# A change to a kernel

A Trainium2 kernel in Tile for eight cores. Each change is traced through the code before it is run; then its result is given, and at the end why.

## The inputs

From the reference program:

~~~python
kernel_name = 'mk_vit_tower_d1_tok_img768_r4_cad461'
~~~

The reference program's inputs, by name, type and shape, before any split over the cores:

~~~text
x: bfloat16 [64, 3, 96, 96]
L0_tok_ln1_g: bfloat16 [768]
L0_tok_ln1_b: bfloat16 [768]
L0_tok_W_lin: bfloat16 [768, 192]
L0_tok_b_lin: bfloat16 [192]
L0_tok_ln2_g: bfloat16 [192]
L0_tok_ln2_b: bfloat16 [192]
L0_tok_pos_embedding: bfloat16 [1, 37, 192]
L0_tok_cls_token: bfloat16 [1, 1, 192]
L0_attn_Wq: bfloat16 [192, 512]
L0_attn_Wk: bfloat16 [192, 512]
L0_attn_Wv: bfloat16 [192, 768]
L0_attn_Wrk: bfloat16 [32, 512]
L0_attn_r_w_bias: bfloat16 [8, 64]
L0_attn_r_r_bias: bfloat16 [8, 64]
L0_attn_Wo: bfloat16 [768, 192]
L0_attn_bo: bfloat16 [192]
L0_ffn_Wg: bfloat16 [192, 8]
L0_ffn_W1: bfloat16 [8, 192, 768]
L0_ffn_b1: bfloat16 [8, 768]
L0_ffn_W2: bfloat16 [8, 768, 192]
L0_ffn_b2: bfloat16 [8, 192]
~~~

## The kernel

This version passes the check below. Lines that stand in the diff are not repeated here, as marked.

~~~python
import numpy as np
import concourse.bass as bass
from concourse import mybir
f32 = mybir.dt.float32
bf16 = mybir.dt.bfloat16
u32 = mybir.dt.uint32
Act = mybir.ActivationFunctionType
Alu = mybir.AluOpType
AX = mybir.AxisListType
NB, T, D = 8, 37, 192
NT = NB * T
GRP = [(0, 3), (3, 3), (6, 2)]
CAP = int(1.25 * 64 * T * 2 / 8)
NREL = 2 * T - 1
def input_shard_spec():
    return {"x": (("core_a", "core_b", "hbm"), None, None, None)}
def _consts():
    import ml_dtypes
    n37 = np.arange(111) % T
    cb = np.zeros((128, 128 + 4 * 111 + NREL), np.float32)
    cb[:, :128] = np.eye(128)
    o = 128
    cb[n37, o + np.arange(111)] = 1.0
    cb[37, o:o + 111] = (n37 == 0)
    cb[38, o:o + 111] = (n37 != 0)
    o += 111
    cb[40, o:o + 111] = (n37 != 0)
    o += 111
    cb[39, o:o + 111] = 1.0
    o += 111
    cb[41, o:o + 111] = 1.0
    o += 111
    pos = np.arange(-T + 1, T, dtype=np.float32)
    pr = np.exp(np.log(T + 1) / 16).astype(np.float32)
    cw = pr ** np.arange(1, 17, dtype=np.float32) - np.float32(1.0)
    emb = (cw[None] > np.abs(pos)[:, None]).astype(np.float32)
    pe = np.concatenate([emb, np.sign(pos)[:, None] * emb], -1)
    cb[:32, o:o + NREL] = pe.T
    dl = np.zeros((8, 8), np.float32)
    for p in range(8):
        dl[p, :p] = 2.0 ** -25
        dl[p, p] = -4.0
    return cb.astype(ml_dtypes.bfloat16), dl
def kernel(tc, ins, outs):
    nc = tc.nc
    out = outs[0]
    x = ins["x"]
    cb_np, dl_np = _consts()
    cb_d = nc.inline_tensor(cb_np, name="cb_const")
    dl_d = nc.inline_tensor(dl_np, name="dl_const")
    RP = 8 * NREL
    rd = nc.dram_tensor("rel_scratch", [4, 128, RP], bf16)
    nc.scalar.preload_act_table_set("natural_log_exp_and_others")
    from contextlib import ExitStack
    with ExitStack() as es:
# ... lines 56 to 62 stand in the diff
            return cp.tile(shape, dt, name=name)
        def mmt(shape, name, dt=f32):
            return pp.tile(shape, dt, name=name, tag="mm", bufs=8)
        XR = [pa.tile([96, ((nb - 1) * 18 + 6) * 96], bf16, name=f"xr{g}") for g, (b0, nb) in enumerate(GRP)]
        Wf = pa.tile([96, 22, D], bf16, name="wlin")
        Gl = persist([96, 22], bf16, "ln1g")
        Bl = persist([96, 22], bf16, "ln1b")
        cb = persist([128, 128 + 4 * 111 + NREL], bf16, "cb")
        ROWS = persist([42, D], bf16, "rows")
        Wq = persist([96, 2, 512], bf16, "wq")
        Wk = persist([96, 2, 512], bf16, "wk_")
        Wv = persist([96, 2, 768], bf16, "wv")
        Wo = persist([96, 8, D], bf16, "wo")
        Wrk = persist([32, 512], bf16, "wrk")
        rb = persist([128, 2, 4], bf16, "rb")
# ... lines 78 to 84 stand in the diff
            return bass.AP(base.tensor, base.offset + a * 24 * inner, [[inner, 3], [48 * inner, 16], [1, width * inner]])
        def xload(g, c, eng):
            b0, nb = GRP[g]
            rows = (nb - 1) * 18 + 6
            base = x[b0:b0 + 1]
            src = bass.AP(base.tensor, base.offset + c * 9216, [[96, 16], [1536, rows], [1, 96]])
            eng.dma_start(out=XR[g][c * 16:c * 16 + 16].rearrange("p (n w) -> p n w", w=96), in_=src)
        def xdup(g, eng):
            nb = GRP[g][1]
            def view(r, o):
                v = XR[g][r]
# ... lines 96 to 124 stand in the diff
        nc.gpsimd.dma_start(out=rb[:, 1], in_=ins["L0_attn_r_r_bias"][:].rearrange("(a c) k -> (c k) a", c=2))
        nc.gpsimd.dma_start(out=Wg[:], in_=ins["L0_ffn_Wg"][:].rearrange("(k p) n -> p k n", p=96))
        nc.gpsimd.dma_start(out=b2[:], in_=ins["L0_ffn_b2"][:, :])
# ... lines 128 to 137 stand in the diff
        ones = persist([128, 128], bf16, "ones")
        nc.vector.memset(ones[:], 1.0)
        epst = persist([128, 1], f32, "epst")
        nc.vector.memset(epst[:], 1e-5)
        XT = [pa.tile([96, 8, nb, T], bf16, name=f"xt{g}") for g, (b0, nb) in enumerate(GRP)]
        X2 = [pa.tile([96, 8, nb, T], bf16, name=f"x2{g}") for g, (b0, nb) in enumerate(GRP)]
        hnT = [persist([96, 2, nb, 64], bf16, f"hnT{g}") for g, (b0, nb) in enumerate(GRP)]
        Q2 = [persist([128, 4, nb, 64], bf16, f"q2{g}") for g, (b0, nb) in enumerate(GRP)]
        KZ = [persist([128, 4, nb, 2, T], bf16, f"kz{g}") for g, (b0, nb) in enumerate(GRP)]
        rkZ = persist([128, 4, 2, NREL], bf16, "rkz")
# ... lines 148 to 171 stand in the diff
        nc.gpsimd.tensor_copy(rbf[:], rb[:])
        dB = persist([128, 4], bf16, "dB")
        nc.gpsimd.tensor_tensor(out=dB[:], in0=rb[:, 0], in1=rb[:, 1], op=Alu.subtract)
        WgF = persist([96, 2, 8], f32, "wgf")
        nc.gpsimd.tensor_copy(WgF[:], Wg[:])
        b2f = persist([8, D], f32, "b2f")
        nc.gpsimd.tensor_copy(b2f[:], b2[:])
        iota = persist([128, NT], f32, "iota")
        nc.gpsimd.iota(iota[:], pattern=[[1, NT]], base=0, channel_multiplier=0, allow_small_or_imprecise_dtypes=True)
        tri = [persist([128, NT], bf16, f"tri{g}") for g in range(3)]
# ... lines 182 to 208 stand in the diff
        c_bc = persist([111, D], f32, "c_bc")
        PB = persist([111, D], f32, "pb")
        g2 = persist([111, D], f32, "g2")
# ... lines 212 to 235 stand in the diff
            v = XR[g][:]
            for hh in range(2):
                src = bass.AP(v.tensor, v.offset + 4 * hh, [list(v.ap[0]), [1, 4], [1728, nb], [16, 36]])
                if hh == 0:
# ... lines 240 to 277 stand in the diff
            for m in range(4):
# ... lines 279 to 297 stand in the diff
                for i in range(2):
                    g, bi = img(2 * j + i)
                    for mm in range(2):
                        m = u * 2 + mm
                        nc.tensor.matmul(ps[64 * i:64 * i + 64, mm], lhsT=Q2[g][:, m, bi, :], rhs=rkZ[:, m], start=True, stop=True)
                dst = RS[j][:, 4 * u:4 * u + 4, :].rearrange("p h r -> p (h r)")
                srcp = ps[:].rearrange("p a b r -> p (a b r)")
                if u == 0:
                    nc.scalar.copy(dst, srcp)
# ... lines 307 to 312 stand in the diff
                nc.sync.dma_start(out=RK[j][64 * i:64 * i + T], in_=sk)
        def attn(j):
            S = mmt([128, 8, T], "S")
            for i in range(2):
                r = slice(64 * i, 64 * i + 64)
                g, bi = img(2 * j + i)
                for m in range(4):
                    o = S[r, 2 * m:2 * m + 2, :]
# ... lines 321 to 454 stand in the diff
            c1 = wk.tile([128, NT], f32, name="c1")
            nc.vector.scalar_tensor_tensor(out=c1[:], in0=OW[:], scalar=PL[:, g, 8:9], in1=tri[g][:], op0=Alu.is_equal, op1=Alu.mult)
            nc.vector.scalar_tensor_tensor(out=C[24 + g][:], in0=OW[:], scalar=PL[:, g, 8:9], in1=c1[:], op0=Alu.is_lt, op1=Alu.add)
        Gv = G[:].rearrange("p r (a b) -> p r a b", b=9)
        nc.vector.tensor_copy(Mb[:, 0:24].rearrange("p (r a) e -> p r a e", a=3), Gv[:, :, :, 0:8])
        Ga = persist([128, 8, 3], f32, "Ga")
# ... lines 461 to 495 stand in the diff
                (recv,) = cc.sems
# ... lines 497 to 499 stand in the diff
~~~

## The check

Each version is built for the chip and then run in the instruction-level simulator with its race detector on. The run must end, and the outputs must be finite and agree with the reference within bounds. A version can fail by a data race, a semaphore race, a deadlock, NaN or inf, wrong values, a read of memory that it has not written, or a refusal by the build. The simulator fills memory that was never written with NaN and refuses most reads of bytes that still belong to an earlier tile. Tile gives a tile its slot at its first write; tiles of one tag take their slots in the order in which the code first writes them, while other ready work may be reordered; a deadlock over slots is found when the kernel is built.

## Change 1, to the kernel above

~~~diff
--- before.py
+++ after.py
@@ -56,7 +56,8 @@
         cp = es.enter_context(tc.sbuf_pool(name="cp", bufs=1))
         wk = es.enter_context(tc.sbuf_pool(name="wk", bufs=2))
         sm = es.enter_context(tc.sbuf_pool(name="sm", bufs=3))
-        pp = es.enter_context(tc.psum_pool(name="pp", bufs=8))
+        pp_cm = tc.psum_pool(name="pp", bufs=8)
+        pp = pp_cm.__enter__()
         pa_cm = tc.sbuf_pool(name="pa", bufs=1)
         pa = pa_cm.__enter__()
         def persist(shape, dt, name):
@@ -78,7 +79,7 @@
         Wg = persist([96, 2, 8], bf16, "wg")
         b2 = persist([8, D], bf16, "b2")
         delta = persist([128, 8], f32, "delta")
-        W1 = [persist([97, 2, 2, 768], bf16, f"w1_{e}") for e in range(4)]
+        W1 = persist([97, 8, 2, 768], bf16, "w1")
         W2 = [persist([128, 2, 3, 2, D], bf16, f"w2_{e}") for e in range(4)]
         def lin(key, a, width, inner):
             base = ins[key][0:1]
@@ -96,29 +97,32 @@
                 return bass.AP(v.tensor, v.offset + o, [list(v.ap[0]), [1728, nb], [1, 568]])
             eng.dma_start(out=view(slice(48, 96), 0), in_=view(slice(0, 48), 8))
         H0, H1 = slice(0, 48), slice(48, 96)
-        for c in range(3):
-            xload(0, c, nc.sync)
+        xload(0, 0, nc.sync)
+        xload(0, 1, nc.scalar)
+        xload(0, 2, nc.sync)
         nc.scalar.dma_start(out=Wf[H0], in_=lin("L0_tok_W_lin", 0, 22, D))
         nc.scalar.dma_start(out=Wf[H1], in_=lin("L0_tok_W_lin", 1, 22, D))
         nc.gpsimd.dma_start(out=Gl[H0], in_=lin("L0_tok_ln1_g", 0, 22, 1))
         nc.gpsimd.dma_start(out=Gl[H1], in_=lin("L0_tok_ln1_g", 1, 22, 1))
         nc.gpsimd.dma_start(out=Bl[H0], in_=lin("L0_tok_ln1_b", 0, 22, 1))
         nc.gpsimd.dma_start(out=Bl[H1], in_=lin("L0_tok_ln1_b", 1, 22, 1))
-        for c in range(3):
-            xload(1, c, nc.sync)
+        xload(1, 0, nc.sync)
+        xdup(0, nc.sync)
         nc.scalar.dma_start(out=cb[:], in_=cb_d[:, :])
+        xload(1, 1, nc.scalar)
+        xload(1, 2, nc.sync)
         nc.scalar.dma_start(out=Wrk[:], in_=ins["L0_attn_Wrk"][:, :])
-        xdup(0, nc.sync)
-        for c in range(3):
-            xload(2, c, nc.sync)
         nc.scalar.dma_start(out=ROWS[0:37], in_=ins["L0_tok_pos_embedding"][0, 0:T])
+        xload(2, 0, nc.scalar)
+        xload(2, 1, nc.sync)
+        xload(2, 2, nc.scalar)
+        xdup(1, nc.sync)
         nc.gpsimd.dma_start(out=ROWS[37:38], in_=ins["L0_tok_cls_token"][0])
         for i, key in ((38, "L0_tok_ln2_b"), (39, "L0_attn_bo"), (40, "L0_tok_ln2_g"), (41, "L0_tok_b_lin")):
             nc.gpsimd.dma_start(out=ROWS[i:i + 1], in_=ins[key][:].unsqueeze(0))
         nc.scalar.dma_start(out=Wq[:], in_=ins["L0_attn_Wq"][:].rearrange("(k p) n -> p k n", p=96))
-        xdup(1, nc.sync)
+        xdup(2, nc.sync)
         nc.sync.dma_start(out=Wk[:], in_=ins["L0_attn_Wk"][:].rearrange("(k p) n -> p k n", p=96))
-        xdup(2, nc.sync)
         nc.sync.dma_start(out=Wv[:], in_=ins["L0_attn_Wv"][:].rearrange("(k p) n -> p k n", p=96))
         nc.sync.dma_start(out=Wo[:], in_=ins["L0_attn_Wo"][:].rearrange("(h p) n -> p h n", p=96))
         nc.gpsimd.dma_start(out=rb[:, 0], in_=ins["L0_attn_r_w_bias"][:].rearrange("(a c) k -> (c k) a", c=2))
@@ -128,10 +132,8 @@
         pid = nc.gpsimd.partition_id()
         nc.gpsimd.dma_start(out=delta[:], in_=dl_d[bass.ds(pid, 1), :].broadcast_to([128, 8]))
         for e in range(4):
-            nc.gpsimd.dma_start(out=W1[e][0:96].rearrange("p e k n -> p (e k) n"), in_=ins["L0_ffn_W1"][2 * e:2 * e + 2].rearrange("e (k p) n -> p (e k) n", p=96))
-            nc.gpsimd.dma_start(out=W1[e][96:97, :, 0], in_=ins["L0_ffn_b1"][2 * e:2 * e + 2].unsqueeze(0))
-        for e in range(4):
-            nc.gpsimd.dma_start(out=W2[e][:].rearrange("p e k r n -> p (e k) (r n)"), in_=ins["L0_ffn_W2"][2 * e:2 * e + 2].rearrange("e (k p r) n -> p (e k) (r n)", p=128, r=2))
+            nc.gpsimd.dma_start(out=W1[0:96, 2 * e:2 * e + 2].rearrange("p e k n -> p (e k) n"), in_=ins["L0_ffn_W1"][2 * e:2 * e + 2].rearrange("e (k p) n -> p (e k) n", p=96))
+        nc.gpsimd.dma_start(out=W1[96:97, :, 0], in_=ins["L0_ffn_b1"][:, :].unsqueeze(0))
         identb = cb[:, 0:128]
         sel = [cb[0:42, 128 + 111 * i:128 + 111 * (i + 1)] for i in range(4)]
         peb = cb[0:32, 128 + 444:128 + 444 + NREL]
@@ -148,24 +150,24 @@
         RK = [persist([128, 8, T], bf16, f"rk{j}") for j in range(4)]
         PP = [persist([128, 8, 64], bf16, f"pp{j}") for j in range(4)]
         PL = persist([128, 3, 9], f32, "pl")
-        xT = [persist([97, 2, nb * T], bf16, f"xT{g}") for g, (b0, nb) in enumerate(GRP)]
+        xT = persist([97, 2, NT], bf16, "xT")
         GW = pa.tile([96, 8, D + 1], bf16, name="gw")
         for g in range(3):
             nc.vector.memset(XT[g][:, :, :, 0:1], 0.0)
+        nc.vector.memset(GW[:, :, D:D + 1], 1.0)
+        nc.vector.memset(rkZ[:], 0.0)
+        for g in range(3):
             nc.vector.memset(hnT[g][:, :, :, T:64], 0.0)
             nc.vector.memset(Q2[g][:, :, :, T:64], 0.0)
-        nc.vector.memset(GW[:, :, D:D + 1], 1.0)
-        nc.vector.memset(rkZ[:], 0.0)
         for g in range(3):
             nc.vector.memset(KZ[g][0:64, :, :, 1, :], 0.0)
             nc.vector.memset(KZ[g][64:128, :, :, 0, :], 0.0)
         for j in range(4):
-            nc.vector.memset(RK[j][32:64], 0.0)
-            nc.vector.memset(RK[j][96:128], 0.0)
-            nc.vector.memset(PP[j][:, :, T:64], 0.0)
-        nc.vector.memset(PL[:], 0.0)
-        for g in range(3):
-            nc.vector.memset(xT[g][96:97], 1.0)
+            nc.gpsimd.memset(RK[j][32:64], 0.0)
+            nc.gpsimd.memset(RK[j][96:128], 0.0)
+            nc.gpsimd.memset(PP[j][:, :, T:64], 0.0)
+        nc.gpsimd.memset(PL[:], 0.0)
+        nc.gpsimd.memset(xT[96:97], 1.0)
         identf = persist([128, 128], f32, "identf")
         nc.gpsimd.tensor_copy(identf[:], identb)
         rbf = persist([128, 2, 4], f32, "rbf")
@@ -182,27 +184,32 @@
         for g in range(3):
             nc.gpsimd.memset(tri[g][:], 1.0)
             nc.gpsimd.affine_select(out=tri[g][:], in_=tri[g][:], pattern=[[1, NT]], compare_op=Alu.is_gt, fill=0.0, base=-111 * g, channel_multiplier=-1)
-        Wj = bass.AP(Wf[:].tensor, Wf[:].offset, [list(Wf[:].ap[0]), [3 * D, 8], [1, D]])
-        Gj = bass.AP(Gl[:].tensor, Gl[:].offset, [list(Gl[:].ap[0]), [3, 8]])
-        nc.vector.tensor_tensor(out=GW[:, :, 0:D], in0=Wj, in1=Gj.unsqueeze(2).broadcast_to([96, 8, D]), op=Alu.mult)
+        Glf = persist([96, 22], f32, "glf")
+        nc.vector.tensor_copy(Glf[:], Gl[:])
+        for j in range(8):
+            if j % 2 == 0:
+                nc.vector.tensor_scalar(out=GW[:, j, 0:D], in0=Wf[:, 3 * j], scalar1=Glf[:, 3 * j:3 * j + 1], scalar2=None, op0=Alu.mult)
+            else:
+                nc.scalar.activation(GW[:, j, 0:D], Wf[:, 3 * j], Act.Copy, scale=Glf[:, 3 * j:3 * j + 1])
         def rstd_of(var_ap, n, tag):
-            l = sm.tile([128, 1], f32, name=f"ln_{tag}")
-            nc.scalar.activation(l[:n], var_ap, Act.Ln, bias=epst[:n])
             r = sm.tile([128, 1], f32, name=f"rs_{tag}")
-            nc.scalar.activation(r[:n], l[:n], Act.Exp, scale=-0.5)
+            nc.gpsimd.tensor_scalar(out=r[:n], in0=var_ap, scalar1=1e-5, scalar2=-0.5, op0=Alu.add, op1=Alu.pow)
             return r
         def lnstats(src, n, tag):
             st = sm.tile([128, 6], f32, name=f"bs_{tag}")
             nc.vector.bn_stats(out=st[:n], in_=src)
             mv = sm.tile([128, 2], f32, name=f"mv_{tag}")
+            yield
             nc.vector.bn_aggr(out=mv[:n], in_=st[:n])
+            yield
             r = rstd_of(mv[:n, 1:2], n, tag)
+            yield
             return mv, r
         h = [persist([111, D], f32, f"h{g}") for g in range(3)]
         hb = [persist([111, D], f32, f"hb{g}") for g in range(3)]
         h2 = [persist([111, D], f32, f"h2{g}") for g in range(3)]
         V = [persist([128, 384], bf16, f"v{b}") for b in range(NB)]
-        OT = [persist([96, 8, 2 * T], bf16, f"ot{j}") for j in range(4)]
+        OT = [persist([96, 8, nb * T], bf16, f"ot{g}") for g, (b0, nb) in enumerate(GRP)]
         RS = [persist([128, 8, NREL], bf16, f"rs{j}") for j in range(4)]
         gate = [persist([111, 8], f32, f"gate{g}") for g in range(3)]
         s_bc = persist([111, D], f32, "s_bc")
@@ -212,24 +219,42 @@
         bo = persist([111, D], f32, "bo")
         def img(b):
             return (0, b) if b < 3 else (1, b - 3) if b < 6 else (2, b - 6)
-        ps = mmt([128, 4, NREL], "ps_rk")
-        for m in range(4):
-            nc.tensor.matmul(ps[:, m], lhsT=Wrk[:, m * 128:(m + 1) * 128], rhs=peb, start=True, stop=True)
-        for c in range(2):
-            nc.vector.tensor_copy(rkZ[c * 64:c * 64 + 64, :, c, :], ps[c * 64:c * 64 + 64])
-        for i, dst in enumerate((PB, g2, bo)):
-            ps = mmt([111, D], "ps_row")
-            nc.tensor.matmul(ps[:], lhsT=sel[i], rhs=ROWS[:], start=True, stop=True)
-            nc.scalar.copy(dst[:], ps[:])
-        ps = mmt([111, D], "ps_c")
-        nc.tensor.matmul(ps[:], lhsT=sel[3], rhs=ROWS[:], start=True, stop=False)
-        for j in range(8):
-            nc.tensor.matmul(ps[:], lhsT=Bl[:, 3 * j:3 * j + 1].broadcast_to([96, 111]), rhs=Wf[:, 3 * j], start=False, stop=(j == 7))
-        nc.scalar.copy(c_bc[:], ps[:])
-        ps = mmt([111, D], "ps_s")
-        for j in range(8):
-            nc.tensor.matmul(ps[:], lhsT=ones[0:96, 0:111], rhs=GW[:, j, 0:D], start=(j == 0), stop=(j == 7))
-        nc.scalar.copy(s_bc[:], ps[:])
+        def drive(gens):
+            gens = list(gens)
+            while gens:
+                nxt = []
+                for gen in gens:
+                    try:
+                        next(gen)
+                        nxt.append(gen)
+                    except StopIteration:
+                        pass
+                gens = nxt
+        def delayed(gen, k):
+            for _ in range(k):
+                yield
+            yield from gen
+        def tables():
+            ps = mmt([128, 4, NREL], "ps_rk")
+            for m in range(4):
+                nc.tensor.matmul(ps[:, m], lhsT=Wrk[:, m * 128:(m + 1) * 128], rhs=peb, start=True, stop=True)
+            for c in range(2):
+                nc.vector.tensor_copy(rkZ[c * 64:c * 64 + 64, :, c, :], ps[c * 64:c * 64 + 64])
+        def rows_s():
+            ps = mmt([111, D], "ps_s")
+            for j in range(8):
+                nc.tensor.matmul(ps[:], lhsT=ones[0:96, 0:111], rhs=GW[:, j, 0:D], start=(j == 0), stop=(j == 7))
+            nc.scalar.copy(s_bc[:], ps[:])
+            ps = mmt([111, D], "ps_c")
+            nc.tensor.matmul(ps[:], lhsT=sel[3], rhs=ROWS[:], start=True, stop=False)
+            for j in range(8):
+                nc.tensor.matmul(ps[:], lhsT=Bl[:, 3 * j:3 * j + 1].broadcast_to([96, 111]), rhs=Wf[:, 3 * j], start=False, stop=(j == 7))
+            nc.scalar.copy(c_bc[:], ps[:])
+        def rows_b():
+            for i, dst in enumerate((PB, g2, bo)):
+                ps = mmt([111, D], "ps_row")
+                nc.tensor.matmul(ps[:], lhsT=sel[i], rhs=ROWS[:], start=True, stop=True)
+                nc.scalar.copy(dst[:], ps[:])
         def tok(g):
             b0, nb = GRP[g]
             n = nb * T
@@ -240,38 +265,53 @@
                     nc.vector.tensor_copy(XT[g][:, 0:4, :, 1:T], src)
                 else:
                     nc.scalar.copy(XT[g][:, 4:8, :, 1:T], src)
-            nc.scalar.activation(X2[g][:], XT[g][:], Act.Square)
+            nc.vector.tensor_tensor(out=X2[g][:, 0:4], in0=XT[g][:, 0:4], in1=XT[g][:, 0:4], op=Alu.mult)
+            nc.scalar.activation(X2[g][:, 4:8], XT[g][:, 4:8], Act.Square)
             ps = mmt([111, D + 4], "ps_tok")
             for j in range(8):
                 nc.tensor.matmul(ps[:n, 0:D + 1], lhsT=XT[g][:, j].rearrange("p b t -> p (b t)"), rhs=GW[:, j], start=(j == 0), stop=(j == 7))
             for j in range(8):
                 nc.tensor.matmul(ps[:n, D + 2:D + 3], lhsT=X2[g][:, j].rearrange("p b t -> p (b t)"), rhs=ones[0:96, 0:1], start=(j == 0), stop=(j == 7))
+            if g == 0:
+                rows_s()
+                rows_b()
+            yield
             mu = sm.tile([128, 1], f32, name="mu1")
             nc.vector.tensor_scalar(out=mu[:n], in0=ps[:n, D:D + 1], scalar1=1.0 / 768, scalar2=None, op0=Alu.mult)
+            yield
             mq = sm.tile([128, 1], f32, name="mq1")
             nc.vector.tensor_tensor(out=mq[:n], in0=mu[:n], in1=mu[:n], op=Alu.mult)
+            yield
             vr = sm.tile([128, 1], f32, name="vr1")
             nc.vector.scalar_tensor_tensor(out=vr[:n], in0=ps[:n, D + 2:D + 3], scalar=1.0 / 768, in1=mq[:n], op0=Alu.mult, op1=Alu.subtract)
+            yield
             rs = rstd_of(vr[:n], n, "l1")
+            yield
             nm = sm.tile([128, 1], f32, name="nm1")
             nc.vector.scalar_tensor_tensor(out=nm[:n], in0=mu[:n], scalar=-1.0, in1=rs[:n], op0=Alu.mult, op1=Alu.mult)
+            yield
             t1 = wk.tile([111, D], f32, name="t1")
             nc.vector.scalar_tensor_tensor(out=t1[:n], in0=s_bc[:n], scalar=nm[:n], in1=c_bc[:n], op0=Alu.mult, op1=Alu.add)
+            yield
             y = wk.tile([111, D], f32, name="y")
             nc.vector.scalar_tensor_tensor(out=y[:n], in0=ps[:n, 0:D], scalar=rs[:n], in1=t1[:n], op0=Alu.mult, op1=Alu.add)
-            mv, rs = lnstats(y[:n], n, "l2")
+            yield
+            mv, rs = yield from lnstats(y[:n], n, "l2")
             yn = wk.tile([111, D], f32, name="yn")
             nc.vector.scalar_tensor_tensor(out=yn[:n], in0=y[:n], scalar=mv[:n, 0:1], in1=g2[:n], op0=Alu.subtract, op1=Alu.mult)
+            yield
             nc.vector.scalar_tensor_tensor(out=h[g][:n], in0=yn[:n], scalar=rs[:n], in1=PB[:n], op0=Alu.mult, op1=Alu.add)
             nc.gpsimd.tensor_tensor(out=hb[g][:n], in0=h[g][:n], in1=bo[:n], op=Alu.add)
-            mv, rs = lnstats(h[g][:n], n, "l3")
+            yield
+            mv, rs = yield from lnstats(h[g][:n], n, "l3")
             hn = wk.tile([111, D], bf16, name="hn")
             nc.vector.tensor_scalar(out=hn[:n], in0=h[g][:n], scalar1=mv[:n, 0:1], scalar2=rs[:n], op0=Alu.subtract, op1=Alu.mult)
+            yield
             pt = mmt([96, 2, 128], "ps_hT", bf16)
             for k in range(2):
                 nc.tensor.transpose(pt[:, k, 0:n], hn[:n, k * 96:(k + 1) * 96], identb[:n, :n])
             nc.scalar.copy(hnT[g][:, :, :, 0:T], pt[:, :, 0:n].rearrange("p k (b t) -> p k b t", t=T))
-        def qkv(g):
+        def q_(g):
             b0, nb = GRP[g]
             n = nb * T
             ps = mmt([128, 4, n], "ps_q")
@@ -279,19 +319,27 @@
                 for k in range(2):
                     nc.tensor.matmul(ps[:, m], lhsT=Wq[:, k, m * 128:(m + 1) * 128], rhs=hnT[g][:, k, :, 0:T], start=(k == 0), stop=(k == 1))
             nc.vector.scalar_tensor_tensor(out=Q2[g][:, :, :, 0:T].rearrange("p m b t -> p (m b) t"), in0=ps[:].rearrange("p m (b t) -> p (m b) t", t=T), scalar=0.125, in1=rbf[:, 1, :].unsqueeze(2).broadcast_to([128, 4, n]), op0=Alu.mult, op1=Alu.add)
+        def k_(g):
+            b0, nb = GRP[g]
+            n = nb * T
             ps = mmt([128, 4, n], "ps_k")
             for m in range(4):
                 for k in range(2):
                     nc.tensor.matmul(ps[:, m], lhsT=Wk[:, k, m * 128:(m + 1) * 128], rhs=hnT[g][:, k, :, 0:T], start=(k == 0), stop=(k == 1))
             nc.scalar.copy(KZ[g][0:64, :, :, 0, :].rearrange("p m b t -> p (m b) t"), ps[0:64].rearrange("p m (b t) -> p (m b) t", t=T))
             nc.vector.tensor_copy(KZ[g][64:128, :, :, 1, :].rearrange("p m b t -> p (m b) t"), ps[64:128].rearrange("p m (b t) -> p (m b) t", t=T))
+        def v_(g):
+            b0, nb = GRP[g]
             for b in range(b0, b0 + nb):
                 ps = mmt([128, 4, 96], "ps_v")
                 for k in range(2):
                     for c in range(2):
                         wv = Wv[:, k, :].rearrange("p (a c v) -> p c a v", c=2, v=96)[:, c]
                         nc.tensor.matmul(ps[64 * c:64 * c + 64], lhsT=hnT[g][:, k, b - b0, :], rhs=wv, start=(k == 0), stop=(k == 1))
-                nc.scalar.copy(V[b][:], ps[:].rearrange("p a v -> p (a v)"))
+                if b % 3 == 2:
+                    nc.vector.tensor_copy(V[b][:], ps[:].rearrange("p a v -> p (a v)"))
+                else:
+                    nc.scalar.copy(V[b][:], ps[:].rearrange("p a v -> p (a v)"))
         def rel(j):
             for u in range(2):
                 ps = mmt([128, 2, 2, NREL], "ps_r")
@@ -307,6 +355,7 @@
                 else:
                     nc.vector.tensor_copy(dst, srcp)
             nc.sync.dma_start(out=rd[j], in_=RS[j][:].rearrange("p h r -> p (h r)"))
+        def rel_back(j):
             for i in range(2):
                 base = rd[j]
                 sk = bass.AP(base.tensor, base.offset + 64 * i * RP + T - 1, [[RP - 1, T], [NREL, 8], [1, T]])
@@ -321,134 +370,162 @@
                     nc.tensor.matmul(o, lhsT=Q2[g][:, m, bi, :], rhs=KZ[g][:, m, bi], start=(m == 0), stop=False, skip_group_check=True)
                     nc.tensor.matmul(o, lhsT=dB[:, m:m + 1].broadcast_to([128, 64]), rhs=KZ[g][:, m, bi], start=False, stop=False, skip_group_check=True)
                 nc.tensor.matmul(S[r], lhsT=identb[:, r], rhs=RK[j][:], start=False, stop=True, skip_group_check=True)
+            yield
             mx = sm.tile([128, 8], f32, name="mx")
             nc.vector.tensor_reduce(out=mx[:], in_=S[:], axis=AX.X, op=Alu.max)
+            yield
             sd = wk.tile([128, 8, T], f32, name="sd")
             nc.vector.tensor_tensor(out=sd[:], in0=S[:], in1=mx[:].unsqueeze(2).broadcast_to([128, 8, T]), op=Alu.subtract)
             ex = wk.tile([128, 8, T], f32, name="ex")
             nc.scalar.activation(ex[:], sd[:], Act.Exp)
+            yield
             su = sm.tile([128, 8], f32, name="su")
             nc.vector.tensor_reduce(out=su[:], in_=ex[:], axis=AX.X, op=Alu.add)
             ri = sm.tile([128, 8], f32, name="ri")
             nc.vector.reciprocal(ri[:], su[:])
             nc.gpsimd.tensor_tensor(out=PP[j][:, :, 0:T], in0=ex[:], in1=ri[:].unsqueeze(2).broadcast_to([128, 8, T]), op=Alu.mult)
+            yield
+            yield
             pt = mmt([128, 4, 128], "ptp", bf16)
             for m in range(4):
                 nc.tensor.transpose(pt[:, m], PP[j][:, 2 * m:2 * m + 2, :].rearrange("p a s -> p (a s)"), identb)
             PT = wk.tile([128, 8, T], bf16, name="PT")
             nc.scalar.copy(PT[:], pt[:].rearrange("p m (i t) -> p (m i) t", i=2)[:, :, 0:T])
+            yield
             for c in range(2):
                 po = mmt([96, 4, 2, T], f"po{c}")
                 for m in range(4):
                     for i in range(2):
                         nc.tensor.matmul(po[:, m, i], lhsT=V[2 * j + i][64 * c:64 * c + T, m * 96:(m + 1) * 96], rhs=PT[64 * c:64 * c + T, 2 * m + i, :], start=True, stop=True)
-                dst = OT[j][:].rearrange("p (m c) t -> p c m t", c=2)[:, c]
-                if c == 0:
-                    nc.vector.tensor_copy(dst, po[:].rearrange("p m i t -> p m (i t)"))
+                def evac(dst, src):
+                    if c == 0:
+                        nc.vector.tensor_copy(dst, src)
+                    else:
+                        nc.scalar.copy(dst, src)
+                if j == 1:
+                    for i in range(2):
+                        g, bi = img(2 + i)
+                        evac(OT[g][:, c::2, bi * T:(bi + 1) * T], po[:, :, i])
                 else:
-                    nc.scalar.copy(dst, po[:].rearrange("p m i t -> p m (i t)"))
+                    g, bi = img(2 * j)
+                    evac(OT[g][:, c::2, bi * T:(bi + 2) * T], po[:].rearrange("p m i t -> p m (i t)"))
         def wo(g):
             b0, nb = GRP[g]
             n = nb * T
+            tsl = slice(b0 * T, b0 * T + n)
             ps = mmt([111, D], "ps_wo")
-            segs = []
-            b = b0
-            while b < b0 + nb:
-                e = min(b0 + nb, (b // 2 + 1) * 2)
-                segs.append((b, e))
-                b = e
-            OG = wk.tile([96, 8, 111], bf16, name="OG")
-            for (bs, be) in segs:
-                nc.gpsimd.tensor_copy(OG[:, :, (bs - b0) * T:(be - b0) * T], OT[bs // 2][:, :, (bs % 2) * T:((bs % 2) + be - bs) * T])
             for hh in range(8):
-                nc.tensor.matmul(ps[:n], lhsT=OG[:, hh, 0:n], rhs=Wo[:, hh], start=(hh == 0), stop=(hh == 7))
+                nc.tensor.matmul(ps[:n], lhsT=OT[g][:, hh, :], rhs=Wo[:, hh], start=(hh == 0), stop=(hh == 7))
+            yield
             nc.vector.tensor_tensor(out=h2[g][:n], in0=ps[:n], in1=hb[g][:n], op=Alu.add)
-            mv, rs = lnstats(h2[g][:n], n, "l4")
+            yield
+            mv, rs = yield from lnstats(h2[g][:n], n, "l4")
             xf = wk.tile([111, D], f32, name="xf")
             nc.vector.tensor_scalar(out=xf[:n], in0=h2[g][:n], scalar1=mv[:n, 0:1], scalar2=rs[:n], op0=Alu.subtract, op1=Alu.mult)
+            yield
             pt = mmt([96, 2, 128], "ps_xT")
             for k in range(2):
                 nc.tensor.transpose(pt[:, k, 0:n], xf[:n, k * 96:(k + 1) * 96], identf[:n, :n])
             xTf = wk.tile([96, 2, 111], f32, name="xTf")
             nc.vector.tensor_copy(xTf[:, :, 0:n], pt[:, :, 0:n])
-            nc.scalar.copy(xT[g][0:96], pt[:, :, 0:n])
+            nc.scalar.copy(xT[0:96, :, tsl], pt[:, :, 0:n])
+            yield
             pg = mmt([111, 8], "ps_g")
             for k in range(2):
                 nc.tensor.matmul(pg[:n], lhsT=xTf[:, k, 0:n], rhs=WgF[:, k], start=(k == 0), stop=(k == 1))
+            yield
             lg = sm.tile([128, 8], f32, name="lg")
             nc.vector.tensor_copy(lg[:n], pg[:n])
+            yield
             m8 = sm.tile([128, 8], f32, name="m8")
             nc.vector.max(out=m8[:n], in_=lg[:n])
-            i8 = sm.tile([128, 8], u32, name="i8")
-            nc.vector.max_index(out=i8[:n], in_max=m8[:n], in_values=lg[:n])
+            yield
             df = sm.tile([128, 1], f32, name="df")
             nc.vector.tensor_tensor(out=df[:n], in0=m8[:n, 1:2], in1=m8[:n, 0:1], op=Alu.subtract)
             e1 = sm.tile([128, 1], f32, name="e1")
             nc.scalar.activation(e1[:n], df[:n], Act.Exp)
+            i8 = sm.tile([128, 8], u32, name="i8")
+            nc.vector.max_index(out=i8[:n], in_max=m8[:n], in_values=lg[:n])
+            yield
             i8f = sm.tile([128, 2], f32, name="i8f")
             nc.vector.tensor_copy(i8f[:n], i8[:n, 0:2])
+            dn = sm.tile([128, 1], f32, name="dn")
+            nc.vector.tensor_scalar(out=dn[:n], in0=e1[:n], scalar1=1.0, scalar2=None, op0=Alu.add)
+            yield
             o1 = sm.tile([128, 8], f32, name="o1")
             nc.vector.tensor_scalar(out=o1[:n], in0=iota[:n, 0:8], scalar1=i8f[:n, 0:1], scalar2=None, op0=Alu.is_equal)
+            w0 = sm.tile([128, 1], f32, name="w0")
+            nc.vector.reciprocal(w0[:n], dn[:n])
             o2 = sm.tile([128, 8], f32, name="o2")
             nc.vector.tensor_scalar(out=o2[:n], in0=iota[:n, 0:8], scalar1=i8f[:n, 1:2], scalar2=None, op0=Alu.is_equal)
+            yield
+            nc.vector.tensor_scalar(out=PL[:n, g, 8:9], in0=w0[:n], scalar1=0.75, scalar2=None, op0=Alu.subtract)
             nc.vector.tensor_tensor(out=PL[:n, g, 0:8], in0=o1[:n], in1=o2[:n], op=Alu.add)
-            dn = sm.tile([128, 1], f32, name="dn")
-            nc.vector.tensor_scalar(out=dn[:n], in0=e1[:n], scalar1=1.0, scalar2=None, op0=Alu.add)
-            w0 = sm.tile([128, 1], f32, name="w0")
-            nc.vector.reciprocal(w0[:n], dn[:n])
-            nc.vector.tensor_scalar(out=PL[:n, g, 8:9], in0=w0[:n], scalar1=0.75, scalar2=None, op0=Alu.subtract)
-            w1 = sm.tile([128, 1], f32, name="w1")
-            nc.vector.tensor_tensor(out=w1[:n], in0=w0[:n], in1=e1[:n], op=Alu.mult)
-            gt = sm.tile([128, 8], f32, name="gt")
-            nc.vector.tensor_scalar(out=gt[:n], in0=o1[:n], scalar1=w0[:n], scalar2=None, op0=Alu.mult)
-            nc.vector.scalar_tensor_tensor(out=gate[g][:n], in0=o2[:n], scalar=w1[:n], in1=gt[:n], op0=Alu.mult, op1=Alu.add)
-        def up(g, e):
-            b0, nb = GRP[g]
-            n = nb * T
-            for q in range(2):
-                ph = mmt([128, 3, n], "ph")
-                for u in range(3):
-                    m = q * 3 + u
-                    cs = slice((m // 2) * 256 + m % 2, (m // 2) * 256 + 256, 2)
-                    nc.tensor.matmul(ph[:, u], lhsT=W1[e // 2][:, e % 2, 0, cs], rhs=xT[g][:, 0, :], start=True, stop=False)
-                    nc.tensor.matmul(ph[:, u], lhsT=W1[e // 2][0:96, e % 2, 1, cs], rhs=xT[g][0:96, 1, :], start=False, stop=True)
-                nc.scalar.activation(Hs[g][e][:, 3 * q:3 * q + 3, :], ph[:], Act.Gelu)
-        tok(0)
-        qkv(0)
+            post.append((g, n, w0, e1, o1, o2))
+        def gates():
+            for g, n, w0, e1, o1, o2 in post:
+                w1 = sm.tile([128, 1], f32, name="w1")
+                nc.gpsimd.tensor_tensor(out=w1[:n], in0=w0[:n], in1=e1[:n], op=Alu.mult)
+                gt = sm.tile([128, 8], f32, name="gt")
+                nc.gpsimd.tensor_scalar(out=gt[:n], in0=o1[:n], scalar1=w0[:n], scalar2=None, op0=Alu.mult)
+                g2t = sm.tile([128, 8], f32, name="g2t")
+                nc.gpsimd.tensor_scalar(out=g2t[:n], in0=o2[:n], scalar1=w1[:n], scalar2=None, op0=Alu.mult)
+                nc.gpsimd.tensor_tensor(out=gate[g][:n], in0=g2t[:n], in1=gt[:n], op=Alu.add)
+        post = []
+        tables()
+        drive([delayed(tok(0), 0), delayed(tok(1), 2), delayed(tok(2), 4)])
+        pa_cm.__exit__(None, None, None)
+        pb = es.enter_context(tc.sbuf_pool(name="pb", bufs=1, reuse_waits="tile"))
+        q_(0)
+        q_(1)
         rel(0)
-        tok(1)
-        qkv(1)
+        k_(0)
+        q_(2)
         rel(1)
         rel(2)
-        attn(0)
-        tok(2)
-        pa_cm.__exit__(None, None, None)
-        pb = es.enter_context(tc.sbuf_pool(name="pb", bufs=1, reuse_waits="tile"))
-        Hs = [[pb.tile([128, 6, nb * T], bf16, name=f"hs{g}_{e}") for e in range(8)] for g, (b0, nb) in enumerate(GRP)]
-        qkv(2)
+        v_(0)
         rel(3)
-        attn(1)
-        wo(0)
-        attn(2)
-        wo(1)
-        attn(3)
-        wo(2)
+        for j in range(4):
+            rel_back(j)
+        for e in range(4):
+            nc.sync.dma_start(out=W2[e][:].rearrange("p e k r n -> p (e k) (r n)"), in_=ins["L0_ffn_W2"][2 * e:2 * e + 2].rearrange("e (k p r) n -> p (e k) (r n)", p=128, r=2))
+        k_(1)
+        v_(1)
+        k_(2)
+        v_(2)
+        drive([delayed(attn(j), j) for j in range(4)])
+        drive([delayed(wo(g), g) for g in range(3)])
+        pp_cm.__exit__(None, None, None)
+        nc.scalar.preload_act_table_set("gelu_and_others")
         G = persist([128, 8, 27], f32, "G")
         grp8 = [list(range(8))]
         with tc.collective(replica_groups=grp8, shared_outs=[G[:]], sems=1) as cc:
             (recv,) = cc.sems
             cc.remote_dma_broadcast_einops(G[:], PL[:].rearrange("p a b -> p (a b)"), remote_sem=recv, repeat="R p f -> S p R f")
             cc.wait_inc(recv, 16, acquire=[G[:]])
+        gates()
+        pq_cm = tc.psum_pool(name="pq", bufs=1, reuse_waits="tile")
+        pq = pq_cm.__enter__()
+        Hs = [pb.tile([128, 6, NT], bf16, name=f"hs{e}") for e in range(8)]
+        def up(e):
+            for q in range(3):
+                ph = pq.tile([128, 2, 512], f32, name="ph", tag="ph", bufs=3)
+                for r in range(2):
+                    cs = slice(q * 256 + r, q * 256 + 256, 2)
+                    nc.tensor.matmul(ph[:, r, 0:NT], lhsT=W1[:, e, 0, cs], rhs=xT[:, 0, :], start=True, stop=False)
+                    nc.tensor.matmul(ph[:, r, 0:NT], lhsT=W1[0:96, e, 1, cs], rhs=xT[0:96, 1, :], start=False, stop=True)
+                nc.scalar.activation(Hs[e][:, 2 * q:2 * q + 2, :], ph[:, :, 0:NT], Act.Gelu)
         acc = [persist([111, D], f32, f"acc{g}") for g in range(3)]
         OB = [persist([nb * T, D], bf16, f"ob{g}") for g, (b0, nb) in enumerate(GRP)]
-        OUTR = [persist([nb * T, 8, D], bf16, f"outr{g}") for g, (b0, nb) in enumerate(GRP)]
-        pw = mmt([128, NT], "pw")
+        OUTR = [pb.tile([nb * T, 8, D], bf16, name=f"outr{g}") for g, (b0, nb) in enumerate(GRP)]
+        up(0)
+        pw = pq.tile([128, NT], f32, name="pw", tag="pr", bufs=1)
         for g, (b0, nb) in enumerate(GRP):
             n = nb * T
             nc.tensor.transpose(pw[:, b0 * T:b0 * T + n], PL[:n, g, 8:9].broadcast_to([n, 128]), identf[:n, :n])
         OW = persist([128, NT], f32, "OW")
         nc.vector.tensor_copy(OW[:], pw[:])
-        C = [persist([128, NT], bf16, f"C{q}") for q in range(27)]
+        C = [pb.tile([128, NT], bf16, name=f"C{q}") for q in range(27)]
         Mb = persist([128, 27, 8], bf16, "Mb")
         nc.vector.tensor_copy(Mb[:, 24:27], PL[:, :, 0:8])
         for g in range(3):
@@ -461,35 +538,44 @@
         nc.vector.tensor_tensor(out=Ga[:], in0=Gv[:, :, :, 8], in1=delta[:].unsqueeze(2).broadcast_to([128, 8, 3]), op=Alu.add)
         for q in range(24):
             nc.vector.tensor_scalar(out=C[q][:], in0=OW[:], scalar1=Ga[:, q // 3, q % 3:q % 3 + 1], scalar2=None, op0=Alu.is_lt)
-        for g in range(3):
-            for e in range(8):
-                up(g, e)
-        pr = mmt([8, NT], "pr")
+        for e in range(1, 8):
+            up(e)
+        pr = pq.tile([8, NT], f32, name="pr", tag="pr2", bufs=1)
         for i, q in enumerate([24, 25, 26] + list(range(24))):
             nc.tensor.matmul(pr[:], lhsT=Mb[:, q], rhs=C[q][:], start=(i == 0), stop=(i == 26))
         kT = persist([8, NT], f32, "kT")
         nc.vector.tensor_scalar(out=kT[:], in0=pr[:], scalar1=float(CAP), scalar2=None, op0=Alu.is_lt)
+        pq_cm.__exit__(None, None, None)
+        pz = es.enter_context(tc.psum_pool(name="pz", bufs=8, reuse_waits="tile"))
+        def pzt(shape, name):
+            return pz.tile(shape, f32, name=name, tag="z", bufs=8)
         of = out[:].rearrange("(r b) t d -> r (b t) d", r=8)
-        for g, (b0, nb) in enumerate(GRP):
+        def keep(g):
+            b0, nb = GRP[g]
             n = nb * T
             ts = slice(b0 * T, b0 * T + n)
-            pk = mmt([111, 8], "pk")
+            pk = pzt([111, 8], "pk")
             nc.tensor.transpose(pk[:n], kT[:, ts], identf[:8, :8])
             nc.vector.tensor_tensor(out=gate[g][:n], in0=gate[g][:n], in1=pk[:n], op=Alu.mult)
-            pk = mmt([8, 128], "pk2")
+            yield
+            pk = pzt([8, 128], "pk2")
             nc.tensor.transpose(pk[:, :n], gate[g][:n], identf[:n, :n])
             gT = sm.tile([8, 128], f32, name="gT")
             nc.vector.tensor_copy(gT[:, :n], pk[:, :n])
-            pk = mmt([111, D], "pk3")
+            yield
+            pk = pzt([111, D], "pk3")
             nc.tensor.matmul(pk[:n], lhsT=gT[:, :n], rhs=b2f[:], start=True, stop=True)
             nc.vector.tensor_tensor(out=acc[g][:n], in0=h2[g][:n], in1=pk[:n], op=Alu.add)
-        for g, (b0, nb) in enumerate(GRP):
+        def down(g):
+            b0, nb = GRP[g]
             n = nb * T
             ts = slice(b0 * T, b0 * T + n)
             for e in range(8):
-                py = mmt([111, D], "py")
+                py = pzt([111, D], "py")
                 for m in range(6):
-                    nc.tensor.matmul(py[:n], lhsT=Hs[g][e][:, m, :], rhs=W2[e // 2][:, e % 2, m // 2, m % 2], start=(m == 0), stop=(m == 5))
+                    nc.tensor.matmul(py[:n], lhsT=Hs[e][:, m, ts], rhs=W2[e // 2][:, e % 2, m // 2, m % 2], start=(m == 0), stop=(m == 5))
+                if g == 0 and e == 0:
+                    drive([keep(0), keep(1), keep(2)])
                 dst = OB[g][:] if e == 7 else acc[g][:n]
                 nc.vector.scalar_tensor_tensor(out=dst, in0=py[:n], scalar=gate[g][:n, e:e + 1], in1=acc[g][:n], op0=Alu.mult, op1=Alu.add)
             with tc.collective(replica_groups=grp8, shared_outs=[OUTR[g][:]], sems=1) as cc:
@@ -497,3 +583,5 @@
                 cc.remote_dma_broadcast_einops(OUTR[g][:], OB[g][:], remote_sem=recv, repeat="R p f -> S p R f")
                 cc.wait_inc(recv, 16, acquire=[OUTR[g][:]])
             nc.sync.dma_start(out=of[:, ts].rearrange("r p d -> p r d"), in_=OUTR[g][:])
+        for g in range(3):
+            down(g)
~~~

### Trace

1. The hunks, in order.
- `pp` is entered by hand (`pp_cm`).
- `W1` becomes one tile, [97, 8, 2, 768].
- Some of the DMAs of `x` move from the sync to the scalar queue, and the duplicates, still on sync, are issued at other places. The `b1` load is one DMA, and the W2 loads move to sync, after `rel_back`.
- `xT` becomes [97, 2, 296], and several memsets move to gpsimd.
- `GW` is scaled by an fp32 copy `Glf` on vector and scalar. `rstd_of` becomes one gpsimd add-then-pow.
- `lnstats`, `tok`, `attn` and `wo` become generators run by `drive`. `OT` is per group and `OG` is gone.
- `qkv` is split into `q_`, `k_`, `v_`, and `rel_back` is split from `rel`.
- `gates` is split off and runs on gpsimd.
- PSUM becomes `pp`, then `pq` (6+1+1 banks), then `pz` (8). `Hs`, `OUTR` and `C` live in `pb`.
- `keep` runs inside `down(0)`.

2. Loads. Is every `x` piece issued before its duplicate? `xload(0, 0..2)` precede `xdup(0, nc.sync)`. `xload(1, 1, nc.scalar)` and `xload(1, 2, nc.sync)` precede `xdup(1)`, and the three `xload(2, …)` precede `xdup(2)`. The queues differ and give no order, but each pair shares the tile `XR[g]`, so Tile adds the waits.

3. W2 on sync. Could it now need a cast, which the Trainium skill gives to GpSimd DMAs only? `Wg` and `b2` are loaded as bf16 and then copied to fp32 (`WgF`, `b2f`), while x, Wq, Wk and Wv go into bf16 tiles on HWDGE queues. That points to bf16 inputs throughout, so there is no cast. Each run is 2·192 elements, 768 runs over 16 engines, 48 each, far below 65,535. The first read of W2 is in `down`, later in the code.

4. `W1` and `xT`. `W1[96:97, :, 0]` is [1, 8, 768] and takes `b1` [8, 768] with a leading 1. `xT[96:97]` is set to 1.0, and `W1[:, e, 0, cs]` against `xT[:, 0, :]` contracts 97 rows, bias included. The k=1 matmul uses rows 0:96 only. `wo` writes `xT[0:96, :, tsl]` with tsl 0:111, 111:222, 222:296, which covers all 296 columns.

5. New operands. `Glf` [96, 22] is fp32 and written before the loop; `3*j` ends at 21. The scalar-engine `scale` is a [96, 1] pointer, a form that engine takes. The gpsimd pow reads `vr` or `mv`, both in SBUF, so no PSUM reaches GpSimd. The `gates` operands are `sm` tiles in SBUF too. The Trainium skill does not say whether GpSimd evaluates pow. Numerically, variance + 1e-5 is positive, so no NaN comes from it.

6. `tok` interleaving with `wk` at two slots. Is `y(2)` stuck behind `y(0)`? With the delays, `y` of group g is written in segment 7, hence rounds 7, 9, 11. `yn(0)`, the last reader of `y(0)`, is segment 11, round 11, and group 0 runs first in a round. So it precedes `y(2)`. `t1`, `yn` and `hn` live one segment each. The `sm` names have three slots for three groups.

7. PSUM in that phase, tag `mm`, 8 slots: `ps_rk`, `ps_tok0`, `ps_s`, `ps_c`, three `ps_row`, `ps_tok1`; then `ps_tok2` is the ninth. It waits at most for the `rkZ` copies out of `ps_rk`, which depend on nothing in `tok`. `ps_hT` of group 0 comes after the last read of `ps_tok0` (`y`). No cycle. `s_bc`, `c_bc`, `PB`, `g2` and `bo` are written by `rows_s()` and `rows_b()` in round 0, ahead of the first read in segment 6.

8. Pool `pa` closes after `drive` of the three `tok`. Are its tiles read later? `Wf` and `GW` are last read in `rows_s` and `tok`; `XR`, `XT` and `X2` in `tok`. Nothing later names them. `pb` waits per tile (`reuse_waits="tile"`). Space: `pb` is 28416 + 15984 + 9216 = 53616 against 41744 for `pa`, so +11872, while `C` and `OUTR` take 25200 out of `cp` and `OG` 3552 out of `wk`. The total falls.

9. Order of the attention pieces. `rel(1)` needs images 2 and 3, groups 0 and 1, and `q_(1)` is earlier. `rel(3)` needs `q_(2)`, also earlier. `rel_back(j)` reads `rd[j]` after the store in the code, a dependence the DRAM tensor carries, as the store and read-back pair did before at closer range. The RK memsets on gpsimd cover rows 32:64 and precede the DMA to rows 0:37; the overlap 32:37 is a tracked write-after-write.

10. `OT` indexing. j=0: group 0, columns 0:74. j=1: image 2 at 74:111 of group 0, image 3 at 0:37 of group 1. j=2: `img(4)`=(1,1), columns 37:111. j=3: group 2, 0:74. Every column is filled, and `c::2` picks heads 2m+c, matching the old view. `evac` reads `c` at once, so the closure is sound. In `attn`, `ex(2)` is written at round 4, after the reads of `ex(0)` at round 3. Slots of `sd` and `PT` behave alike.

11. `wo` and `post`. `w0`, `e1`, `o1` and `o2` survive until `gates()`: three groups, three slots each, and no fourth allocation. `xTf(2)` waits for `pg(0)`, independent of group 2. PL rows past n stay at the memset 0.0.

12. PSUM handover. `ph` is [128, 2, 512] fp32, two banks, 296 columns in each, so each matmul stays in one bank. Three of them are 6 banks; `pw` and `pr` add two: 8. The activation reads two banks in one instruction, which the Trainium skill allows on trn2. m=2q+r keeps the old slice. No `mmt` call follows `pp_cm.__exit__` in the printed lines.

13. `pz`, 8 slots. Order: py0, three `pk`, three `pk2`, `pk3(0)` eighth, `pk3(1)` ninth. Could `pk3(1)` wait for py0, whose reader follows `keep` in the code? The `pk` tiles are released by the gate multiplies, and the `pk2` path that precedes `pk3` already reads their result, so free slots exist. Even in a fixed ring, py0's reader needs only `acc[0]` and `gate[0]`, from `pk3(0)`; it is ready work and may go ahead of `acc[1]`. No cycle.

14. `OUTR` in `pb` is a remote destination on bytes once in `pa`. Could a peer write early? A peer reaches its `OUTR` broadcast only after waiting for G from every core, and this core sends PL after `wo`, hence after all `tok` reads of `pa`.

15. Weighing. No fault came out on the printed lines. The riskiest new access is the ninth `pz` tile in `keep`, closed by the gate multiplies that free the first `pk` slots. What remains is builder behaviour: gpsimd pow, and closing `pp` while `pb` is open. The forecast is that the version passes.

Verdict before the run: it passes the check (chance of passing: 77 in 100).

### Result

The version was refused by the build.

~~~text
AssertionError: tensor_scalar on nc.gpsimd: op0=add and op1=pow must each be one of bypass, add, subtract, mult, max, min, is_equal, is_gt, is_ge, is_le, is_lt, the Pool engine's TENSOR_SCALAR op set (neuron-cc: NCC_IXCG966 "Instruction engine check failed (Pool)"; a bit-vector op pair is a Vector-engine-only form there, NCC_IBIR766). not_equal and the bit-vector ops run on nc.vector.tensor_scalar; divide, pow, mod and abs_max on neither engine's tensor_scalar
~~~

## Trying a fix

The message refuses a `tensor_scalar` on `nc.gpsimd` with `op0=add` and `op1=pow`: the Pool set it lists has add but no pow. The only printed line with that pair is in `rstd_of`, where the change replaced the `Act.Ln` and `Act.Exp` activations. `tok` reaches it for tag `l1`, then `lnstats` for `l2`, `l3` and, from `wo`, `l4`. All four share the one helper and its pair of operations, which is what the message refuses, so the values of the variance play no part. The message also bars pow from the Vector engine's `tensor_scalar`, so changing the engine would not help. A repair must supply (variance + 1e-5) to the power -0.5 in legal operations. The two former activations do that as exp(-0.5 * ln(variance + 1e-5)), with `epst` and the preloaded `natural_log_exp_and_others` set still in place. The other printed Pool `tensor_scalar` calls, in `gates`, use only `mult`.

~~~diff
--- before.py
+++ after.py
@@ -194,5 +194,7 @@
         def rstd_of(var_ap, n, tag):
             r = sm.tile([128, 1], f32, name=f"rs_{tag}")
-            nc.gpsimd.tensor_scalar(out=r[:n], in0=var_ap, scalar1=1e-5, scalar2=-0.5, op0=Alu.add, op1=Alu.pow)
+            l = sm.tile([128, 1], f32, name=f"ln_{tag}")
+            nc.scalar.activation(l[:n], var_ap, Act.Ln, bias=epst[:n])
+            nc.scalar.activation(r[:n], l[:n], Act.Exp, scale=-0.5)
             return r
         def lnstats(src, n, tag):
~~~

No pow remains, and the restored activations are those of the passing version. Each `ln_` tile is consumed at once by its `Exp`, so three slots per tag cannot close a cycle. The cost is four small tags, 48 bytes of payload per partition before padding, against a total that the change lowers. The refusal came while `tok` was traced, so `attn`, the pool handovers and `OUTR` on reused bytes are still untested. They hold most of the remaining risk. Chance of passing: 70 in 100.

The patched version passed the check.

The run confirms that the version builds and passes with the Ln and Exp pair back; it was not run on a chip. The patch cures the fault for the check. It gives up one part of the change, the single add-then-pow on gpsimd, and puts two activations per call back on the scalar engine. The other hunks passed only together, so none is proven alone. The printed code shows no second place to mend.

## Why change 1 failed

The rule that decides is the build's, and the message prints it: each operation of a Pool `tensor_scalar` must be in the set that the engine has. Where the operand lies and whether its sign is safe do not enter into it. Before the change `rstd_of` held two ScalarE activations, so this check on `tensor_scalar` never applied to it.

On a chip. The build refuses this version, so no program exists and nothing reaches a chip.

The trace in hindsight. Step 5 stood on the failing line. It checked the memory of the gpsimd pow's operand and the sign of its value, left open whether the engine takes the operation, and moved on. Step 15 then named the pow as remaining builder behaviour and still forecast a pass. Its statement that no fault came out on the printed lines was false, since the `rstd_of` line is printed.

The diff held a warning: the change replaced a working Ln and Exp pair on ScalarE by the only use of `Alu.pow` in the printed code. The full list of allowed operations is printed only in the message.

Step 15 named the ninth `pz` tile as the riskiest new access, which was the wrong place: the patched version keeps it and passed. Step 6's round numbers (`y` in segment 7, `yn` in 11) hold for the patched version too, since the patch adds no `yield`.

To carry over. When a change moves arithmetic to another engine's `tensor_scalar`, check each `op0` and `op1` against that engine's allowed set; the message refuses `pow` in the `tensor_scalar` of both GpSimd and VectorE, so a reciprocal square root written that way does not build.
